# Early residual-projection evacuation on ScalarE: staging-buffer waits, and the schedule of the first histogram windows

A Trainium2 kernel in raw Bass, reviewed for correctness before it was run.

## The reference

~~~python
import numpy as np
import jax
import jax.numpy as jnp
def _softmax(x, axis=-1):
    return jax.nn.softmax(x, axis=axis)
def _gelu(x):
    return jax.nn.gelu(x, approximate=True)
def _silu(x):
    return jax.nn.silu(x)
def _sigmoid(x):
    return jax.nn.sigmoid(x)
def _layernorm(x, axis=-1, eps=1e-05):
    m = jnp.mean(x, axis=axis, keepdims=True)
    v = jnp.var(x, axis=axis, keepdims=True)
    return (x - m) / jnp.sqrt(v + eps)
def _scatter_add(tgt, idx, src, axis=0):
    return tgt.at[idx].add(src)
def _segment_sum(src, seg, n):
    return jax.ops.segment_sum(src, seg, n)
kernel_name = 'mk_gnn_ffn_d1_gnn_r8_72ebfb'
def setup_inputs(seed: int=0):
    np.random.seed(seed)
    _w = jnp.asarray
    def _rec_inputs():
        import jax
        import jax.numpy as jnp
        _gk = jax.random.key(seed)
        x = -0.000364 + 1 * jax.random.normal(jax.random.fold_in(_gk, 1), (1250, 768), jnp.float32)
        src = jax.random.randint(jax.random.fold_in(_gk, 2), (40000,), 0, 1250, jnp.int32)
        dst = jax.random.randint(jax.random.fold_in(_gk, 3), (40000,), 0, 1250, jnp.int32)
        _o = jnp.argsort(dst, stable=True)
        src = src[_o]
        dst = dst[_o]
        return (x, src, dst)
    x, src, dst = _rec_inputs()
    def _L0_gnn_setup():
        import jax, jax.numpy as jnp
        import numpy as np
        N_NODES = 2500
        N_EDGES = 20000
        IN_DIM = 768
        HID = 256
        HEADS = 4
        OUT_DIM = 768
        LN_EPS = 1e-05
        def _add_self_loops(edge_index, n):
            loop = jnp.arange(n, dtype=edge_index.dtype)
            return jnp.concatenate([edge_index, jnp.stack([loop, loop])], axis=1)
        def gat_conv(x, edge_index, W, a_src, a_dst, bias, heads, out_ch, concat):
            n = x.shape[0]
            ei = _add_self_loops(edge_index, n)
            src, dst = (ei[0], ei[1])
            xl = (x @ W).reshape(n, heads, out_ch)
            alpha_src = jnp.einsum('nhc,hc->nh', xl, a_src)
            alpha_dst = jnp.einsum('nhc,hc->nh', xl, a_dst)
            e = jax.nn.leaky_relu(alpha_src[src] + alpha_dst[dst], 0.2)
            m = jax.ops.segment_max(e, dst, num_segments=n)
            e = jnp.exp(e - m[dst])
            s = jax.ops.segment_sum(e, dst, num_segments=n)
            alpha = e / (s[dst] + 1e-16)
            msg = xl[src] * alpha[:, :, None]
            out = jax.ops.segment_sum(msg, dst, num_segments=n)
            out = out.reshape(n, heads * out_ch) if concat else out.mean(axis=1)
            return out + bias
        def layer_norm(x, g, b):
            mu = jnp.mean(x, axis=-1, keepdims=True)
            var = jnp.var(x, axis=-1, keepdims=True)
            return (x - mu) * jax.lax.rsqrt(var + LN_EPS) * g + b
        key = jax.random.key(seed)
        ks = jax.random.split(key, 16)
        s = 0.02
        HC = HID * HEADS
        return {'x': jax.random.normal(ks[0], (N_NODES, IN_DIM), jnp.float32), 'edge_index': jax.random.randint(ks[1], (2, N_EDGES), 0, N_NODES, jnp.int64 if jax.config.jax_enable_x64 else jnp.int32), 'W1': jax.random.normal(ks[2], (IN_DIM, HC), jnp.float32) * s, 'a_src1': jax.random.normal(ks[3], (HEADS, HID), jnp.float32) * s, 'a_dst1': jax.random.normal(ks[4], (HEADS, HID), jnp.float32) * s, 'b1': jnp.zeros((HC,), jnp.float32), 'g1': jnp.ones((HC,), jnp.float32), 'be1': jnp.zeros((HC,), jnp.float32), 'Wr1': jax.random.normal(ks[5], (IN_DIM, HC), jnp.float32) * s, 'br1': jnp.zeros((HC,), jnp.float32), 'W2': jax.random.normal(ks[6], (HC, OUT_DIM), jnp.float32) * s, 'a_src2': jax.random.normal(ks[7], (1, OUT_DIM), jnp.float32) * s, 'a_dst2': jax.random.normal(ks[8], (1, OUT_DIM), jnp.float32) * s, 'b2': jnp.zeros((OUT_DIM,), jnp.float32), 'g2': jnp.ones((OUT_DIM,), jnp.float32), 'be2': jnp.zeros((OUT_DIM,), jnp.float32), 'Wr2': jax.random.normal(ks[9], (HC, OUT_DIM), jnp.float32) * s, 'br2': jnp.zeros((OUT_DIM,), jnp.float32)}
    _L0_gnn_all = _L0_gnn_setup()
    _L0_gnn_in = {k: v for k, v in _L0_gnn_all.items() if k in ('W1', 'a_src1', 'a_dst1', 'b1', 'g1', 'be1', 'Wr1', 'br1', 'W2', 'a_src2', 'a_dst2', 'b2', 'g2', 'be2', 'Wr2', 'br2')}
    del _L0_gnn_all
    def _L0_ffn_setup():
        import jax, jax.numpy as jnp
        import numpy as np
        E = 8
        K = 2
        D = 768
        I = 384
        B, S = (2, 256)
        key = jax.random.key(seed)
        ks = jax.random.split(key, 8)
        x = jax.random.normal(ks[0], (B, S, D), dtype=jnp.float32)
        W1 = jax.random.normal(ks[1], (E, D, I), dtype=jnp.float32) * 0.02
        b1 = jnp.zeros((E, I), dtype=jnp.float32)
        W2 = jax.random.normal(ks[2], (E, I, D), dtype=jnp.float32) * 0.02
        b2 = jnp.zeros((E, D), dtype=jnp.float32)
        Wr = jax.random.normal(ks[3], (D, E), dtype=jnp.float32) * 0.02
        br = jnp.zeros((E,), dtype=jnp.float32)
        return {'x': x, 'W1': W1, 'b1': b1, 'W2': W2, 'b2': b2, 'Wr': Wr, 'br': br}
    _L0_ffn_all = _L0_ffn_setup()
    _L0_ffn_in = {k: v for k, v in _L0_ffn_all.items() if k in ('W1', 'b1', 'W2', 'b2', 'Wr', 'br')}
    del _L0_ffn_all
    return {'x': x, 'src': src, 'dst': dst, 'L0_gnn_W1': _L0_gnn_in['W1'], 'L0_gnn_a_src1': _L0_gnn_in['a_src1'], 'L0_gnn_a_dst1': _L0_gnn_in['a_dst1'], 'L0_gnn_b1': _L0_gnn_in['b1'], 'L0_gnn_g1': _L0_gnn_in['g1'], 'L0_gnn_be1': _L0_gnn_in['be1'], 'L0_gnn_Wr1': _L0_gnn_in['Wr1'], 'L0_gnn_br1': _L0_gnn_in['br1'], 'L0_gnn_W2': _L0_gnn_in['W2'], 'L0_gnn_a_src2': _L0_gnn_in['a_src2'], 'L0_gnn_a_dst2': _L0_gnn_in['a_dst2'], 'L0_gnn_b2': _L0_gnn_in['b2'], 'L0_gnn_g2': _L0_gnn_in['g2'], 'L0_gnn_be2': _L0_gnn_in['be2'], 'L0_gnn_Wr2': _L0_gnn_in['Wr2'], 'L0_gnn_br2': _L0_gnn_in['br2'], 'L0_ffn_W1': _L0_ffn_in['W1'], 'L0_ffn_b1': _L0_ffn_in['b1'], 'L0_ffn_W2': _L0_ffn_in['W2'], 'L0_ffn_b2': _L0_ffn_in['b2'], 'L0_ffn_Wr': _L0_ffn_in['Wr'], 'L0_ffn_br': _L0_ffn_in['br']}
def reference(x, src, dst, L0_gnn_W1, L0_gnn_a_src1, L0_gnn_a_dst1, L0_gnn_b1, L0_gnn_g1, L0_gnn_be1, L0_gnn_Wr1, L0_gnn_br1, L0_gnn_W2, L0_gnn_a_src2, L0_gnn_a_dst2, L0_gnn_b2, L0_gnn_g2, L0_gnn_be2, L0_gnn_Wr2, L0_gnn_br2, L0_ffn_W1, L0_ffn_b1, L0_ffn_W2, L0_ffn_b2, L0_ffn_Wr, L0_ffn_br):
    import jax
    import jax.numpy as jnp
    def _L0_gnn_ref(x, edge_index, W1, a_src1, a_dst1, b1, g1, be1, Wr1, br1, W2, a_src2, a_dst2, b2, g2, be2, Wr2, br2):
        import jax, jax.numpy as jnp
        import numpy as np
        N_NODES = 2500
        N_EDGES = 20000
        IN_DIM = 768
        HID = 256
        HEADS = 4
        OUT_DIM = 768
        LN_EPS = 1e-05
        def _add_self_loops(edge_index, n):
            loop = jnp.arange(n, dtype=edge_index.dtype)
            return jnp.concatenate([edge_index, jnp.stack([loop, loop])], axis=1)
        def gat_conv(x, edge_index, W, a_src, a_dst, bias, heads, out_ch, concat):
            n = x.shape[0]
            ei = _add_self_loops(edge_index, n)
            src, dst = (ei[0], ei[1])
            xl = (x @ W).reshape(n, heads, out_ch)
            alpha_src = jnp.einsum('nhc,hc->nh', xl, a_src)
            alpha_dst = jnp.einsum('nhc,hc->nh', xl, a_dst)
            e = jax.nn.leaky_relu(alpha_src[src] + alpha_dst[dst], 0.2)
            m = jax.ops.segment_max(e, dst, num_segments=n)
            e = jnp.exp(e - m[dst])
            s = jax.ops.segment_sum(e, dst, num_segments=n)
            alpha = e / (s[dst] + 1e-16)
            msg = xl[src] * alpha[:, :, None]
            out = jax.ops.segment_sum(msg, dst, num_segments=n)
            out = out.reshape(n, heads * out_ch) if concat else out.mean(axis=1)
            return out + bias
        def layer_norm(x, g, b):
            mu = jnp.mean(x, axis=-1, keepdims=True)
            var = jnp.var(x, axis=-1, keepdims=True)
            return (x - mu) * jax.lax.rsqrt(var + LN_EPS) * g + b
        h0 = x
        h = gat_conv(x, edge_index, W1, a_src1, a_dst1, b1, HEADS, HID, True)
        h = layer_norm(h, g1, be1)
        h = jax.nn.relu(h)
        h = h + (h0 @ Wr1 + br1)
        h1 = h
        h = gat_conv(h, edge_index, W2, a_src2, a_dst2, b2, 1, OUT_DIM, False)
        h = layer_norm(h, g2, be2)
        h = h + (h1 @ Wr2 + br2)
        return h
    def _L0_ffn_ref(x, W1, b1, W2, b2, Wr, br):
        import jax, jax.numpy as jnp
        import numpy as np
        E = 8
        K = 2
        D = 768
        I = 384
        B, S = (2, 256)
        Bv, Sv, Dv = x.shape
        xf = x.reshape(-1, Dv)
        logits = xf @ Wr + br
        gates = jax.nn.softmax(logits, axis=-1)
        top_g, top_i = jax.lax.top_k(gates, K)
        out = jnp.zeros_like(xf)
        for e in range(E):
            w_e = jnp.sum(top_g * (top_i == e), axis=-1)
            h = jax.nn.gelu(xf @ W1[e] + b1[e], approximate=False)
            y = h @ W2[e] + b2[e]
            out = out + w_e[:, None] * y
        return out.reshape(Bv, Sv, Dv)
    edge_index = jnp.stack([src, dst])
    x = x + _L0_gnn_ref(_layernorm(x, axis=-1), edge_index, L0_gnn_W1, L0_gnn_a_src1, L0_gnn_a_dst1, L0_gnn_b1, L0_gnn_g1, L0_gnn_be1, L0_gnn_Wr1, L0_gnn_br1, L0_gnn_W2, L0_gnn_a_src2, L0_gnn_a_dst2, L0_gnn_b2, L0_gnn_g2, L0_gnn_be2, L0_gnn_Wr2, L0_gnn_br2)
    x = x + _L0_ffn_ref(_layernorm(x, axis=-1)[None], L0_ffn_W1, L0_ffn_b1, L0_ffn_W2, L0_ffn_b2, L0_ffn_Wr, L0_ffn_br)[0]
    return x
_drawn_inputs = setup_inputs
def setup_inputs(seed=0):
    import zlib
    import numpy as np
    out = dict(_drawn_inputs(seed))
    spreads = {'L0_gnn_b1': (0.0, 0.1),
     'L0_gnn_g1': (1.0, 0.2),
     'L0_gnn_be1': (0.0, 0.1),
     'L0_gnn_br1': (0.0, 0.1),
     'L0_gnn_b2': (0.0, 0.1),
     'L0_gnn_g2': (1.0, 0.2),
     'L0_gnn_be2': (0.0, 0.1),
     'L0_gnn_br2': (0.0, 0.1),
     'L0_ffn_b1': (0.0, 0.8),
     'L0_ffn_b2': (0.0, 0.422),
     'L0_ffn_br': (0.0, 0.486)}
    factors = {'L0_gnn_a_dst1': 5.346, 'L0_gnn_a_src2': 2.683, 'L0_gnn_a_dst2': 5.381}
    for name, (base, spread) in spreads.items():
        noise = np.random.default_rng([zlib.crc32(name.encode()), seed]).standard_normal(out[name].shape)
        drawn = base * np.exp(spread * noise) if base else spread * noise
        out[name] = jnp.asarray(drawn.astype(out[name].dtype))
    for name, factor in factors.items():
        out[name] = (out[name] * factor).astype(out[name].dtype)
    return out
~~~

## The kernel before

This version failed with a data race:

~~~text
RaceCondition: Single-core race (core 0)
WRITE(RW2X) without proper synchronization with prior op READ(RW2X) which is DVE instruction #20, but this WRITE is only synchronized with DVE instructions through #15.
Prior Instruction I-738 : DVE TensorScalarPtr wait:S[dve_own]>=12 out=[dt.float32@RW2X_set+11468:[[22568, 50], [1, 320]]] in=[dt.float32@RW2X_set+11148:[[22568, 50], [1, 320]], -1000, dt.float32@RW2X_set+10124:[[22568, 50], [1, 320]]] op0=AluOpType.mult reverse0=False op1=AluOpType.add reverse1=False apply_transpose=False is_tensor_scalar_addr=False is_scalar_tensor_tensor=True is_tensor_tensor_scan=False negate_second_output=False  update:S[dve_own]++1
Current Instruction I-7478 : ACT TensorCopy wait:S[res1_done]>=1 out=[dt.float32@RW2X_set+10124:[[22568, 125], [1, 512]]] in=[dt.float32@PSA_set:[[4096, 125], [1, 512]]]  update:S[res1_kept]++1
~~~

Parts that the change does not touch are left out, as marked.

~~~python
from contextlib import ExitStack
import numpy as np
import concourse.bass as bass
from concourse import mybir
F32 = mybir.dt.float32
BF16 = mybir.dt.bfloat16
I32 = mybir.dt.int32
U32 = mybir.dt.uint32
I16 = mybir.dt.int16
U16 = mybir.dt.uint16
ALU = mybir.AluOpType
ACT = mybir.ActivationFunctionType
AX = mybir.AxisListType.X
ds = bass.ds
N, D = 1250, 768
TP, NT = 125, 10
H, HC = 4, 256
C1 = H * HC
NE = 40000
EG, CG, EK = 80, 4, 125
NCH = EG * CG
GC = 8
WD, NW = 25, 50
OB = 5
PW, NP = 2 * WD, NW // 2
MT = -(-NCH // GC)
R0 = 6
WIN = (2, 2, 2, 2, 2, 2, 3, 3, 3, 2)
# ... lines 29 to 31 left out
E, FI = 8, 384
KF = FI // 128
CAP = 1280
XR = D + 1 + E
NONE = 1 << 20
NEG = -1.0e30
EPS = 1e-5
SLOPE = 0.2
MAGIC = 12582912.0
CHUNKS = [(0, 4), (4, 4), (8, 2)]
XW = HC + 1
D2 = D // 2
DW = D2 + 1
HN = N // 2
HT = NT // 2
PASSES = 2 * H
EBUF = 4
LM = (5 * 512, 2 * 512)
# ... lines 50 to 52 left out
PAIR = ((0, 1), (2, 4), (5, 6))
ROUTE = (9, 18, 26, 34, 43, 51, 60, 69, 78)
# ... lines 55 to 68 left out
def gnn_ffn(nc, x, src, dst, W1, a_src1, a_dst1, b1, g1, be1, Wr1, br1, W2, a_src2, a_dst2, b2, g2, be2, Wr2,
            br2, F1, fb1, F2, fb2, Fr, fbr, out):
    res1_d = nc.dram_tensor("res1_d", (NT, TP, C1), F32, kind="Internal").ap()
    xr_d = nc.dram_tensor("xr_d", (NT, TP, D), F32, kind="Internal").ap()
    adm_d = nc.dram_tensor("adm_d", (2, H, NT, TP), F32, kind="Internal").ap()
    xs_d = nc.dram_tensor("xs_d", (E * CAP, XR), F32, kind="Internal").ap()
    out_t = out.rearrange("(t p) d -> t p d", p=TP)
    with ExitStack() as ctx:
        def region(name, words):
            return ctx.enter_context(nc.sbuf_tensor(name, [128, words], F32))
        def sem(name):
            return ctx.enter_context(nc.semaphore(name))
        RX = region("RX", NT * D)
        RW1 = region("RW1", KD * (W1C + C1))
        RC = region("RC", NT * N // 2)
        RW2X = region("RW2X", K1 * X2 + NT * H * XW)
        RW2 = RW2X[:, 0:K1 * X2]
        RXL = RW2X[:, K1 * X2:K1 * X2 + NT * H * XW]
        RB = region("RB", 3 * C1 + 16)
        RK = region("RK", 1276)
# ... lines 89 to 211 left out
        WE = KD * FI + KF * D
        WRING = 4
# ... lines 214 to 241 left out
        TR = 4
# ... lines 243 to 249 left out
        PSA = ctx.enter_context(nc.psum_tensor("PSA", [128, 8 * 512], F32))
# ... lines 251 to 283 left out
        hist_kept = sem("hist_kept")
        res1_stored = sem("res1_stored")
        ones_ready = sem("ones_ready")
        asb_done = sem("asb_done")
# ... lines 288 to 384 left out
        def _(sp):
# ... lines 386 to 404 left out
            for t in range(R0 // 2):
                sp.wait_ge(res1_kept, 2 * t + 2)
                rows(sp, res1_d[t], rst_e[t % 2], res1_stored)
            for t in range(NT):
                sp.wait_ge(dense_act, 3 * t + 3)
                zero_rows(xs_d, t)
            for t in range(R0 // 2, NT):
                sp.wait_ge(res1_kept, 2 * t + 2)
                rows(sp, res1_d[t], rst, res1_stored)
            sp.wait_ge(res1_stored, 32 * NT)
            sp.wait_ge(admT_ready, 1)
            sp.dma_start(adm_d.rearrange("q h t d -> (q h t) d"), admT).then_inc(adm_stored, 16)
# ... lines 417 to 626 left out
        def _(dve):
# ... lines 628 to 698 left out
            def wa1_sums():
                dve.wait_ge(ld_a, 32)
                for i in range(2 * H * KD):
                    kk, m, h = i // (2 * H), i // H % 2, i % H
                    if kk == 0 and m == 0 and h % 2 == 0:
                        dve.wait_ge(ld_w1[h // 2], 16)
                    if i >= 3:
# ... lines 706 to 901 left out
            def d_top(t):
                b = t % 2
                dve.wait_ge(router_done, t + 1)
                own.link(v.tensor_tensor(lgk[:, b, :], ps[7][0:TP, 256:264], fbr_bc, ALU.add))
                v.memset(pause, 0.0)
                own.link(v.max(mx8, lgk[:, b, :]))
                v.memset(pause, 0.0)
                own.link(v.max_index(ix8, mx8, lgk[:, b, :]))
                own.link(v.tensor_copy(ixf, ix8))
                v.tensor_scalar(oh[:, 0, :], iota8, ixf[:, 0:1], None, ALU.is_equal)
                own.link(v.tensor_scalar(oh[:, 1, :], iota8, ixf[:, 1:2], None, ALU.is_equal))
                v.tensor_tensor(ohs, oh[:, 0, :], oh[:, 1, :], ALU.add).then_inc(top_ready, 1)
                v.tensor_scalar(nmx[:, b:b + 1], mx8[:, 0:1], -1.0, None, ALU.mult).then_inc(gate_arg, 1)
            def d_pos(t):
                b = t % 2
                dve.wait_ge(rank_done, t + 1)
                own.link(v.tensor_tensor(posn, ps[7][0:TP, 272:280], base8, ALU.add))
                own.link(v.tensor_tensor(acum, acum, ohs, ALU.add))
                for m in range(2):
                    own.link(v.tensor_tensor(jnk8, oh[:, m, :], posn, ALU.mult))
                    own.link(v.tensor_reduce(posf[:, m:m + 1], jnk8, AX, ALU.add))
                dve.wait_ge(gate_exp, t + 1)
                own.link(v.reciprocal(gsum[:, b:b + 1], gsum[:, b:b + 1]))
                v.tensor_scalar(xfr[b][:, D + 1:XR], gex[:, b, :], gsum[:, b:b + 1], None, ALU.mult)
                v.tensor_copy(xfr[b][:, D:D + 1].bitcast(I32), tok[:, t:t + 1])
                v.tensor_copy(pos_all[:, t, :], posf).then_inc(pos_ready, 1)
                dve.wait_ge(pos_ready, t + 1)
            dve.wait_ge(ld_d, 32)
            dve.wait_ge(ld_wr, 32)
            for t in range(NT):
                d_norm(t)
                if t:
                    d_top(t - 1)
                d_x1(t)
                if t:
                    d_pos(t - 1)
                d_xf(t)
            d_top(NT - 1)
            d_pos(NT - 1)
            dve.wait_ge(count_done, 1)
            own.link(v.tensor_copy(cnt_f, ps[7][0:1, 0:8]))
            own.link(v.tensor_scalar(n_f, cnt_f, 1.0 / 128, 127.0 / 128 - 0.498, ALU.mult, ALU.add))
            own.link(v.tensor_scalar(n_f, n_f, MAGIC, -MAGIC, ALU.add, ALU.add))
            own.link(v.tensor_scalar(n_f[:, 0:1], n_f[:, 0:1], 1.0, None, ALU.max))
            own.link(v.tensor_tensor_scan(incl, one8, n_f, 0.0, ALU.mult, ALU.add))
            own.link(v.tensor_scalar(jump, n_f, -128.0, float(CAP), ALU.mult, ALU.add))
            own.link(v.tensor_tensor(past, iota32[:, :, None].to_broadcast([1, 32, E - 1]),
                                     incl[:, None, 0:E - 1].to_broadcast([1, 32, E - 1]), ALU.is_ge))
            own.link(v.tensor_tensor(hops, past, jump[:, None, 0:E - 1].to_broadcast([1, 32, E - 1]), ALU.mult))
            v.tensor_reduce(slot_f[:, 0, :], past, AX, ALU.add)
            own.link(v.tensor_reduce(slot_f[:, 1, :], hops, AX, ALU.add))
            own.link(v.scalar_tensor_tensor(slot_f[:, 1, :], iota32, 128.0, slot_f[:, 1, :], ALU.mult, ALU.add))
            own.link(v.tensor_scalar(slot_f[:, 1, :], slot_f[:, 1, :], float(E * CAP - 128), None, ALU.min))
            own.link(v.tensor_tensor(hops, past, n_f[:, None, 0:E - 1].to_broadcast([1, 32, E - 1]), ALU.mult))
            own.link(v.tensor_reduce(slot_f[:, 3, :], hops, AX, ALU.add))
            own.link(v.tensor_scalar(slot_f[:, 3, :], slot_f[:, 3, :], 1.0, 16.0, ALU.max, ALU.mult))
            own.link(v.tensor_copy(slot_f[:, 2, 0:8], incl))
            own.link(v.tensor_scalar(slot_f[:, 2, 8:9], incl[:, 7:8], -1.0, None, ALU.add))
            v.tensor_copy(slot_i, slot_f).then_inc(slots_ready, 1)
            dve.wait_ge(slots_ready, 1)
            def expert(n):
                return dve.value_load(slot_i[0:1, 0, ds(n, 1)], min_val=0, max_val=E - 1)
            def add_b1(n):
                if isinstance(n, int) and n == 0:
                    e = 0
                else:
                    e = expert(n)
                dve.wait_ge(mm1_done, n + 1)
                if not (isinstance(n, int) and n == 0):
                    dve.wait_ge(h_turned, n)
                v.tensor_tensor(gb, ps[2][:, 0:FI], fb1_bc[:, ds(e * FI, FI)], ALU.add).then_inc(h_added, 1)
            def add_b2(n):
                dve.wait_ge(mm2_done, n + 1)
                dve.wait_ge(bias_ready, n + 1)
                dve.wait_ge(y_ready, n)
                for m in range(2):
                    last = v.scalar_tensor_tensor(ya[:, m * 384:(m + 1) * 384], ps[4 + m][:, 0:384], gate_now,
                                                  fb2g[:, m * 384:(m + 1) * 384], ALU.mult, ALU.add)
                last.then_inc(y_drained, 1)
                dve.wait_ge(y_drained, n + 1)
                dve.wait_ge(base_loaded, n * 16 + 16)
                dve.wait_ge(y_stored, n * 16)
                v.tensor_tensor(yb, ya, base, ALU.add).then_inc(y_ready, 1)
            dve.wait_ge(ld_fb, 32)
            total = dve.value_load(slot_i[0:1, 2, 7:8], min_val=1, max_val=27)
            add_b1(0)
            with dve.Fori(1, total) as n:
                add_b1(n)
                add_b2(n - 1)
            add_b2(dve.value_load(slot_i[0:1, 2, 8:9], min_val=0, max_val=26))
        @block.scalar
        def _(act):
            s = nc.scalar
            def xt_keep(t):
                act.wait_ge(xt_turned, t + 1)
                s.copy(xTt[t][:, 0:4, :].rearrange("p a b -> p (a b)"), ps[6][:, 0:4 * TP]).then_inc(xt_ready, 1)
                s.copy(xTt[t][:, 4:6, :].rearrange("p a b -> p (a b)"), ps[7][:, 0:2 * TP]).then_inc(xt_ready, 1)
            def dense_keep(t, c):
                act.wait_ge(dense_done, 3 * t + c + 1)
                if c == 0:
                    last = s.copy(xl[:, t, 0:2, 0:HC], r3(ps[0][0:TP, :], 2))
                elif c == 1:
                    last = s.copy(xl[:, t, 2, 0:HC], ps[1][0:TP, 0:HC])
                else:
                    s.copy(xl[:, t, 3, 0:HC], ps[4][0:TP, 0:HC])
                    last = s.copy(as_ad[:, t, :], ps[4][0:TP, HC:HC + 8])
                last.then_inc(dense_act, 1)
            def hist_keep(w):
                act.wait_ge(hist_done, w + 1)
                s.copy(cnt[:, :, w * PW:(w + 1) * PW], r3(ps[2 + w % 2][0:TP, 0:NT * PW], NT)).then_inc(hist_kept, 1)
            def norm(t):
                b = t % 2
                act.wait_ge(rstd_ready, t + 1)
                if t >= 2:
                    act.wait_ge(xt_turned, t - 1)
                s.activation(xn[b], xall[:, t, :], ACT.Identity, bias=nm2[:, b:b + 1],
                             scale=rs2[:, b:b + 1]).then_inc(xn_ready, 1)
            def res_keep(n):
                t, j = divmod(n, 2)
                act.wait_ge(res1_done, n + 1)
                if j == 0 and t in (2,):
                    act.wait_ge(res1_stored, 32 * (t - 1))
                if j == 0 and t > R0 // 2:
                    act.wait_ge(res1_stored, 32 * t)
                to = rst_e[t % 2] if n < R0 else rst
                s.copy(to[:, j * 512:(j + 1) * 512], ps[j][0:TP, :]).then_inc(res1_kept, 1)
            xt_keep(0)
            for t in range(R0 // 2):
                res_keep(2 * t)
                norm(t + 1)
                if t:
                    hist_keep(t - 1)
                res_keep(2 * t + 1)
                xt_keep(t + 1)
            hist_keep(1)
            w = 2
            for t in range(NT):
                dense_keep(t, 0)
                if t + 4 < NT:
                    norm(t + 4)
                hist_keep(w)
                dense_keep(t, 1)
                dense_keep(t, 2)
                if t + 4 < NT:
                    xt_keep(t + 4)
                for i in range(1, WIN[t]):
                    hist_keep(w + i)
                w += WIN[t]
            def mask(t):
                if t == 0:
                    act.wait_ge(hist_kept, NP)
                else:
                    act.wait_ge(lm_done, t)
                s.activation(lmt, cnt[:, :, t * TP:(t + 1) * TP], ACT.Relu, bias=ones[0:TP, 0:1],
                             scale=-1.0).then_inc(lmt_ready, 1)
            act.wait_ge(dense_act, 3 * NT)
            mask(0)
            res_keep(R0)
            res_keep(R0 + 1)
            for h in range(H):
                for c, (b0, nb) in enumerate(CHUNKS):
                    i = 3 * h + c
                    act.wait_ge(asb_done, i + 1)
                    s.copy(as_bc[:, h, b0 * TP:(b0 + nb) * TP], ps[2 + i % 3][0:TP, 0:nb * TP]).then_inc(asb_kept, 1)
                if h == 0:
                    mask(1)
            for t in range(1, NT):
                res_keep(R0 + t + 1)
                if t + 1 < NT:
                    mask(t + 1)
            res_keep(2 * NT - 3)
            def rrow_keep(c):
                act.wait_ge(rrow_done, c + 1)
                s.copy(rrow[0][:, c * 500:(c + 1) * 500], ps[5 + c % 3][0:TP, 0:500]).then_inc(rrow_kept, 1)
            def exps(p, m):
                h, i = p // 2, p * NT + m
                if m == 0 and p % 2 == 0:
                    if h:
                        act.wait_ge(rrow_loaded[h], 32)
                    else:
                        act.wait_ge(rrow_kept, 5)
                if i >= EBUF:
                    step_wait(act, i - EBUF)
                for q, bias in enumerate((as_ad[:, m, h:h + 1], as_sl[:, m, h:h + 1])):
                    r0 = (p % 2) * N + q * HN
                    last = s.activation(ering[:, i % EBUF, q], rrow[h][:, r0:r0 + HN], ACT.Exp, bias=bias)
                last.then_inc(exp_ready, 1)
            def hb_keep(p, i):
                n = HT * p + i
                act.wait_ge(tile_done, n + 1)
                s.copy(hb[:, (p % 2) * HT + i, p // 2, :], ps[n % 7][0:TP, 0:XW]).then_inc(hb_kept, 1)
            def h1_keep(t):
                for m in range(2):
                    act.wait_ge(h1_turned, 2 * t + m + 1)
                    s.copy(h1T[t % 3][:, 4 * m:4 * m + 4, :], r3(ps[5 + m][:, 0:4 * TP], 4)).then_inc(h1_kept, 1)
            def proj_keep(t):
                for m in range(2):
                    act.wait_ge(proj_done, 2 * t + m + 1)
                    s.copy(xl2[:, t, m, 0:D2], ps[m][0:TP, 0:D2]).then_inc(proj_kept, 1)
            for c in range(5):
                rrow_keep(c)
            res_keep(2 * NT - 2)
            act.wait_ge(adm_turned, 1)
            s.copy(admT, ps[7][0:2 * H * NT, 0:TP]).then_inc(admT_ready, 1)
            for i in range(EBUF):
                exps(0, i)
                if i == 0:
                    res_keep(2 * NT - 1)
            for p in range(PASSES):
                for m in range(NT):
                    if p * NT + m >= EBUF:
                        exps(p, m)
                    if p and m == 2:
                        for i in range(3):
                            hb_keep(p - 1, i)
                    if p and m in (3, 4):
                        hb_keep(p - 1, m)
            for i in range(HT):
                hb_keep(PASSES - 1, i)
            h1_keep(0)
            for t in range(NT):
                proj_keep(t)
                if t + 1 < NT:
                    h1_keep(t + 1)
            def mask2(t):
                if t >= 2:
                    act.wait_ge(lm2_done, t - 1)
                s.activation(lmt2[:, t % 2], cnt[:, :, t * TP:(t + 1) * TP], ACT.Relu, bias=ones[0:TP, 0:1],
                             scale=-1.0).then_inc(lmt2_ready, 1)
            act.wait_ge(h1_ready, NT)
            mask2(0)
            mask2(1)
            for c, (b0, nb) in enumerate(CHUNKS):
                act.wait_ge(asb2_done, c + 1)
                s.copy(as2_bc[:, b0 * TP:(b0 + nb) * TP], ps[c][0:TP, 0:nb * TP]).then_inc(asb2_kept, 1)
            for t in range(2, NT):
                mask2(t)
            for c in range(5):
                act.wait_ge(rrow2_done, c + 1)
                s.copy(r2row[:, c * 500:(c + 1) * 500], ps[RR2[c]][0:TP, 0:500]).then_inc(rrow2_kept, 1)
            act.wait_ge(rrow2_kept, 5)
            for m in range(NT):
                if m == NT - 1:
                    act.wait_ge(res2_done, NT)
                s.activation(p2[m], r2row[:, 0:N], ACT.Exp, bias=as2c[:, m:m + 1])
                if m:
                    act.wait_ge(exp2_joined, m)
                s.activation(e2b, r2row[:, N:2 * N], ACT.Exp, bias=as2_sl[:, m:m + 1]).then_inc(exp2_ready, 1)
            for t in range(NT):
                act.wait_ge(xf_turned, t + 1)
                s.copy(xfT[:, 0:4, :], r3(ps[3][:, 0:4 * TP], 4)).then_inc(xf_kept, 1)
                s.copy(xfT[:, 4:6, :], r3(ps[7][:, 0:2 * TP], 2)).then_inc(xf_kept, 1)
                act.wait_ge(gate_arg, t + 1)
                s.activation(gex[:, t % 2, :], lgk[:, t % 2, :], ACT.Exp, bias=nmx[:, t % 2:t % 2 + 1],
                             accum_out=gsum[:, t % 2:t % 2 + 1]).then_inc(gate_exp, 1)
# ... lines 1157 to 1160 left out
            def xs_keep(n):
                act.wait_ge(xs_turned, n + 1)
                if not (isinstance(n, int) and n == 0):
                    act.wait_ge(mm1_done, n)
                s.copy(xsT[:, 0:4, :], r3(ps[0][:, 0:512], 4)).then_inc(xs_kept, 1)
# ... lines 1166 to 1173 left out
            def bias2(n):
                e = act.value_load(slot_i[0:1, 0, ds(n, 1)], min_val=0, max_val=E - 1)
                at = act.snap(tg_at(n) + e + 1, min_val=1, max_val=TR * (1 + E) - 1)
                if not (isinstance(n, int) and n == 0):
                    act.wait_ge(y_drained, n)
                act.wait_ge(tg_kept, n + 1)
                s.copy(gate_now, tgr[:, ds(at, 1)]).then_inc(gate_set, 1)
                act.wait_ge(gate_set, n + 1)
                s.activation(fb2g, fb2_bc[:, ds(e * D, D)], ACT.Copy, scale=gate_now).then_inc(bias_ready, 1)
            def gelu(n):
                act.wait_ge(h_added, n + 1)
                s.activation(gb, gb, ACT.Gelu).then_inc(h_ready, 1)
            def h_keep(n):
                act.wait_ge(h_turned, n + 1)
                if not (isinstance(n, int) and n == 0):
                    act.wait_ge(mm2_done, n)
                s.copy(hT, r3(ps[3][:, 0:FI], KF)).then_inc(h_kept, 1)
            xs_keep(0)
            act.wait_ge(slots_ready, 1)
            total = act.value_load(slot_i[0:1, 2, 7:8], min_val=1, max_val=27)
            load_xs(1)
            gelu(0)
            xs_keep(1)
            load_xs(2)
            h_keep(0)
            with act.Fori(1, total) as n:
                gelu(n)
                bias2(n - 1)
                xs_keep(n + 1)
                load_xs(n + 2)
                h_keep(n)
            bias2(act.value_load(slot_i[0:1, 2, 8:9], min_val=0, max_val=26))
            act.wait_ge(xs_loaded, act.snap(total * 16 + 32))
            s.copy(pausea, one8[:, 0:1])
        @block.tensor
        def _(pe):
            mm = nc.tensor.matmul
            tr = nc.tensor.transpose
            idt = ident[0:TP, 0:TP]
            def turn_x(t):
                pe.wait_ge(xn_ready, t + 1)
                if t:
                    pe.wait_ge(xt_ready, 2 * t)
                for kk in range(KD):
                    last = tr(ps[6 + kk // 4][:, (kk % 4) * TP:(kk % 4 + 1) * TP], xn[t % 2][:, kk * 128:(kk + 1) * 128], idt)
                last.then_inc(xt_turned, 1)
            def res1(n):
                t, j = divmod(n, 2)
                if n < 2:
                    pe.wait_ge(ld_wr1[n], 16)
                else:
                    pe.wait_ge(res1_kept, n - 1)
                if n == R0:
                    pe.wait_ge(dense_act, 3 * NT)
                for kk in range(KD):
                    last = mm(ps[j][0:TP, :], xTt[t][:, kk, :], wr1s[:, kk, j * 512:(j + 1) * 512], start=(kk == 0),
                              stop=(kk == KD - 1))
                last.then_inc(res1_done, 1)
            def dense(t, c):
                bank, c0, c1 = ((0, 0, 2 * HC), (1, 2 * HC, 3 * HC), (4, 3 * HC, W1C))[c]
                if t:
                    pe.wait_ge(dense_act, 3 * t - 2 + c)
                elif c == 0:
                    pe.wait_ge(ld_w1[0], 16)
                    pe.wait_ge(res1_kept, R0 - 1)
                elif c == 1:
                    pe.wait_ge(ld_w1[1], 16)
                    pe.wait_ge(res1_kept, R0)
                else:
                    pe.wait_ge(wa1_ready, 1)
                for kk in range(KD):
                    last = mm(ps[bank][0:TP, 0:c1 - c0], xTt[t][:, kk, :], w1s[:, kk, c0:c1], start=(kk == 0),
                              stop=(kk == KD - 1))
                last.then_inc(dense_done, 1)
            def hist(w):
                if w >= 2:
                    pe.wait_ge(hist_kept, w - 1)
                bank = ps[2 + w % 2][0:TP, 0:NT * PW]
                mm(bank, zb[:, 0:TP], zb, start=True, stop=False, skip_group_check=True)
                for i in range(2):
                    n = 2 * w + i
                    b = n % OB
                    word = pe.value_load(tab_i[0:1, n:n + 1], min_val=512, max_val=(1 << 24) - 1)
                    trips = pe.snap((word >> 9) & 63).with_bounds(min_val=1, max_val=MT)
                    off = pe.snap(word >> 15).with_bounds(min_val=0, max_val=MT * NW // OB)
                    hp = r3(bank, NT)[:, :, i * WD:(i + 1) * WD]
                    with pe.Fori(0, trips) as r:
                        pe.wait_ge(onehot_ready[b], pe.snap(off + r + 1))
                        for c in range(GC):
                            last = mm(hp, ohq[:, b, c * TP:(c + 1) * TP], r3(ohk[:, b, c, :], NT), start=False,
                                      stop=False, skip_group_check=True)
                        last.then_inc(onehot_free[b], 1)
                d0 = w * PW
                for t in range(d0 // TP, (d0 + PW - 1) // TP + 1):
                    n0, n1 = max(d0, t * TP), min(d0 + PW, (t + 1) * TP)
                    last = mm(ps[2 + w % 2][0:TP, t * PW + n0 - d0:t * PW + n1 - d0], identb, identb[:, n0 - t * TP:n1 - t * TP],
                              start=False, stop=True, skip_group_check=True)
                last.then_inc(hist_done, 1)
            for b in range(OB):
                pe.sem_inc(onehot_free[b], 1)
            pe.wait_ge(ident_ready, 1)
            turn_x(0)
            pe.wait_ge(edges_ready, 1)
            for c in range(CG):
                tr(ps[4][0:TP, c * EG:(c + 1) * EG], e_q[:, c * EK:(c + 1) * EK], ident[0:EG, 0:EG])
                tr(ps[5][0:TP, c * EG:(c + 1) * EG], e_b[:, c * EK:(c + 1) * EK], ident[0:EG, 0:EG])
            for i in range(2 * CG):
                last = mm(ps[2 + i // CG][0:NW, i % CG * EG:(i % CG + 1) * EG], gbc[:, i, :], ident[0:EG, 0:EG], start=True,
                          stop=True)
            last.then_inc(edges_turned, 1)
            pe.wait_ge(xt_ready, 2)
            res1(0)
            pe.wait_ge(range_cols, 1)
            mm(ps[2][0:1, 0:NW], lhc[:, 0:1], ident[0:NW, 0:NW], start=True, stop=True)
            mm(ps[2][0:1, 64:64 + NW], lhc[:, 2:3], ident[0:NW, 0:NW], start=True, stop=True).then_inc(range_rows, 1)
            res1(1)
            pe.wait_ge(consts, 1)
            pe.wait_ge(table_ready, 1)
            turn_x(1)
            for t in range(1, R0 // 2):
                pe.wait_ge(xt_ready, 2 * t + 2)
                res1(2 * t)
                hist(t - 1)
                res1(2 * t + 1)
                turn_x(t + 1)
            hist(1)
            w = 2
            for t in range(NT):
                pe.wait_ge(xt_ready, 2 * t + 2)
                dense(t, 0)
                hist(w)
                dense(t, 1)
                dense(t, 2)
                if t + 4 < NT:
                    turn_x(t + 4)
                for i in range(1, WIN[t]):
                    hist(w + i)
                w += WIN[t]
            def spread(out, col):
                return mm(out, col.to_broadcast([TP, TP]), idt, start=True, stop=True)
            def mask_turn(t, lm0, src):
                for m in range(NT):
                    c0 = lm0 + m * TP
                    cut = min(TP, -c0 % 512)
                    for n0, n1 in ((0, cut), (cut, TP)):
                        if n1 > n0:
                            last = mm(PSA[0:TP, c0 + n0:c0 + n1], src[:, m, :], negib[:, n0:n1], start=True, stop=True)
                return last
            res1(R0)
            res1(R0 + 1)
            pe.wait_ge(xt_ready, 2 * NT)
            pe.wait_ge(hist_kept, NP)
            pe.wait_ge(lmt_ready, 1)
            mask_turn(0, LM[0], lmt).then_inc(lm_done, 1)
            for h in range(H):
                for c, (b0, nb) in enumerate(CHUNKS):
                    i = 3 * h + c
                    if i >= 3:
                        pe.wait_ge(asb_kept, i - 2)
                    for m in range(nb):
                        last = spread(ps[2 + i % 3][0:TP, m * TP:(m + 1) * TP], as_ad[:, b0 + m, h:h + 1])
                    last.then_inc(asb_done, 1)
            for t in range(1, NT):
                res1(R0 + t + 1)
                pe.wait_ge(lmt_ready, t + 1)
                if t == 1:
                    pe.wait_ge(asb_kept, 3 * H)
                else:
                    pe.wait_ge(max_step, H * (t - 1))
                mask_turn(t, LM[t % 2], lmt).then_inc(lm_done, 1)
            res1(2 * NT - 3)
            def rrow_turn(h, c):
                bank = 5 + c % 3
                if c >= 3:
                    pe.wait_ge(rrow_kept, c - 2)
                for n in range(4):
                    half, q, i = (4 * c + n) // 10, (4 * c + n) // 5 % 2, (4 * c + n) % 5
                    last = spread(ps[bank][0:TP, n * TP:(n + 1) * TP], adm[:, q, h, half * HT + i:half * HT + i + 1])
                last.then_inc(rrow_done, 1)
            def turn_h1(t):
                pe.wait_ge(h1_ready, t + 1)
                if t:
                    pe.wait_ge(h1_kept, 2 * t)
                else:
                    pe.wait_ge(hb_kept, HT * (PASSES - 1))
                for m in range(2):
                    for q in range(4):
                        last = tr(ps[5 + m][:, q * TP:(q + 1) * TP], hn[t % 2][:, (4 * m + q) * 128:(4 * m + q + 1) * 128], idt)
                    last.then_inc(h1_turned, 1)
            pe.wait_ge(adm_ready, 1)
            for c in range(5):
                rrow_turn(0, c)
            res1(2 * NT - 2)
            pe.wait_ge(rrow_kept, 3)
            tr(ps[7][0:2 * H * NT, 0:TP], adm.rearrange("p q h t -> p (q h t)"), idt).then_inc(adm_turned, 1)
            res1(2 * NT - 1)
            pe.wait_ge(res1_kept, 2 * NT)
            pe.wait_ge(ones_ready, 1)
            for p in range(PASSES):
                for m in range(NT):
                    pe.wait_ge(prob_ready, p * NT + m + 1)
                    for i in range(HT):
                        n = HT * p + i
                        if m == 0 and n in (5, 6):
                            pe.wait_ge(rrow_kept, 5)
                        if m == 0 and n >= 7:
                            pe.wait_ge(hb_kept, n - 6)
                        last = mm(ps[n % 7][0:TP, 0:XW], ering[:, (p * NT + m) % EBUF, 0, i * TP:(i + 1) * TP],
                                  xl[:, m, p // 2, :], start=(m == 0), stop=(m == NT - 1))
                        if m == NT - 1:
                            last.then_inc(tile_done, 1)
                    if m < NT - 1:
                        last.then_inc(row_step, 1)
            def proj(t):
                pe.wait_ge(h1_kept, 2 * t + 2)
                if t:
                    pe.wait_ge(proj_kept, 2 * t)
                else:
                    pe.wait_ge(hb_kept, HT * (PASSES - 1) + 2)
                for m in range(2):
                    for kk in range(K1):
                        last = mm(ps[m][0:TP, 0:D2], h1T[t % 3][:, kk, :], w2s[:, kk, m * D2:(m + 1) * D2], start=(kk == 0),
                                  stop=(kk == K1 - 1))
                    last.then_inc(proj_done, 1)
            def res2(t, i0, i1):
                if i0 == 0 and t:
                    pe.wait_ge(xr_ready, t)
                for i in range(i0, i1):
                    m, kk = divmod(i, K1)
                    if t == 0 and kk == 0:
                        pe.wait_ge(ld_wr2[m], 16)
                    last = mm(ps[RB2[m]][0:TP, 0:D2], h1T[t % 3][:, kk, :], wr2s[:, kk, m * D2:(m + 1) * D2], start=(kk == 0),
                              stop=(kk == K1 - 1))
                if i1 == 2 * K1:
                    last.then_inc(res2_done, 1)
            turn_h1(0)
            pe.wait_ge(ld_w2, 16)
            for t in range(NT):
                proj(t)
                if t + 1 < NT:
                    turn_h1(t + 1)
                if t == 1:
                    pe.wait_ge(hb_kept, HT * PASSES)
                if 1 <= t <= NT - 3:
                    res2(t - 1, 0, 2 * K1)
            pe.wait_ge(lmt2_ready, 1)
# ... lines 1420 to 1445 left out
            def d_row(t, m):
                pe.wait_ge(prob2_ready, m + 1)
                if m == 0 and t >= 3:
                    pe.wait_ge(norm2_done, t - 2)
                for c in range(2):
# ... lines 1451 to 1499 left out
            def xs_turn(n):
                pe.wait_ge(xs_loaded, 16 * (n + 1))
                if not (isinstance(n, int) and n == 0):
                    pe.wait_ge(xs_kept, 2 * n)
                for kk in range(KD):
                    last = tr(ps[kk // 4][:, (kk % 4) * 128:(kk % 4 + 1) * 128], xs[:, kk * 128:(kk + 1) * 128], ident)
                last.then_inc(xs_turned, 1)
            def mm1(n):
                e = 0 if isinstance(n, int) and n == 0 else expert(n)
                w0 = 0 if isinstance(n, int) and n == 0 else pe.snap((e % WRING) * WE, min_val=0, max_val=(WRING - 1) * WE)
                pe.wait_ge(w_ready, e + 1)
                pe.wait_ge(xs_kept, 2 * n + 2)
                if not (isinstance(n, int) and n == 0):
                    pe.wait_ge(h_added, n)
                for kk in range(KD):
# ... lines 1515 to 1517 left out
            def mm2(n):
                e = expert(n)
                w0 = pe.snap((e % WRING) * WE + KD * FI, min_val=0, max_val=WRING * WE)
                pe.wait_ge(h_kept, n + 1)
                if not (isinstance(n, int) and n == 0):
                    pe.wait_ge(y_drained, n)
                for kk in range(KF):
# ... lines 1525 to 1528 left out
            def h_turn(n):
                pe.wait_ge(h_ready, n + 1)
                if not (isinstance(n, int) and n == 0):
                    pe.wait_ge(h_kept, n)
                for kk in range(KF):
# ... lines 1534 to 1547 left out
_INS = ["x", "src", "dst", "L0_gnn_W1", "L0_gnn_a_src1", "L0_gnn_a_dst1", "L0_gnn_b1", "L0_gnn_g1", "L0_gnn_be1",
# ... lines 1549 to 1551 left out
def kernel(**inputs):
# ... lines 1553 to 1556 left out
    for name in _INS:
        a = np.ascontiguousarray(inputs[name])
        arrays[f"in_{name}"] = a
        args.append(nc.dram_tensor(f"in_{name}", a.shape, mybir.dt.from_np(a.dtype), kind="ExternalInput").ap())
    args.append(nc.dram_tensor("out_0", (N, D), F32, kind="ExternalOutput").ap())
# ... lines 1562 to 1565 left out
~~~

## The change

The first three node tiles have their residual projection computed early, the first of them while the edge tables are being built, and ScalarE evacuates each half from PSUM into one of two staging buffers in `RW2X`. The first evacuation now waits for `range_cols`, so VectorE has finished with the range scratch that shares those words. The third tile waits for the first tile's store before it takes buffer 0 again. With `R0 = 6` the early loop already covers histogram windows 0 and 1, so the extra `hist(1)` / `hist_keep(1)` pair after the loop is removed on both engines.

~~~diff
--- before.py
+++ after.py
@@ -1018,10 +1018,12 @@
                              scale=rs2[:, b:b + 1]).then_inc(xn_ready, 1)
             def res_keep(n):
                 t, j = divmod(n, 2)
                 act.wait_ge(res1_done, n + 1)
-                if j == 0 and t in (2,):
-                    act.wait_ge(res1_stored, 32 * (t - 1))
+                if n == 0:
+                    act.wait_ge(range_cols, 1)
+                if n == 4:
+                    act.wait_ge(res1_stored, 32)
                 if j == 0 and t > R0 // 2:
                     act.wait_ge(res1_stored, 32 * t)
                 to = rst_e[t % 2] if n < R0 else rst
                 s.copy(to[:, j * 512:(j + 1) * 512], ps[j][0:TP, :]).then_inc(res1_kept, 1)
@@ -1032,9 +1034,8 @@
                 if t:
                     hist_keep(t - 1)
                 res_keep(2 * t + 1)
                 xt_keep(t + 1)
-            hist_keep(1)
             w = 2
             for t in range(NT):
                 dense_keep(t, 0)
                 if t + 4 < NT:
@@ -1295,9 +1296,8 @@
                 res1(2 * t)
                 hist(t - 1)
                 res1(2 * t + 1)
                 turn_x(t + 1)
-            hist(1)
             w = 2
             for t in range(NT):
                 pe.wait_ge(xt_ready, 2 * t + 2)
                 dense(t, 0)
~~~

## The check

The check is the build for the chip, then a run in the instruction-level simulator with its race detector on. The run must end, and the outputs must be finite and agree with the reference within bounds. The ways it can end:

A. it passes
B. a data race: two accesses to the same memory (SBUF, PSUM or DRAM) that nothing orders, a PSUM bank conflict among them
C. a semaphore race: a wait that different increments can meet, or an increment or clear that is not ordered with a wait and can change what the wait sees
D. deadlock or hang: instructions wait on each other for ever, whether the build finds the cycle, the simulator stops, or the run times out
E. NaN or inf turns up in an output or on the way
F. wrong values: finite, but they differ from the reference by more than the check allows
G. a read of memory that was never written or still holds another tile's data, or an access out of bounds
H. the build refuses the kernel: no space, an operand or instruction that the hardware rules do not allow, or a check of the builder such as low-precision accumulation
I. the chip stops the program with an error

## The review, before the run

**Reported race.** ACT's `res_keep(0)` wrote `RW2X+10124..10635` while DVE #20 was reading `10124..10443`. ACT was ordered only through DVE #15. The new `act.wait_ge(range_cols, 1)` waits for the `lhc` columns, which PE transposes next. #20 looks like part of computing them, so the signal should come later. The DVE lines are hidden, so a later read of that scratch cannot be excluded.
- `res_keep(1)` needs `res1(1)`, which PE issues after its own `range_cols` wait.
- `res_keep(2)` onward comes after `table_ready`.

**Cycle from the new wait.** `range_cols` needs `edges_turned`, which PE signals before `res1(0)`. PE needs only `xt_ready` from ACT, and `xt_keep(0)` precedes `res_keep(0)`. No cycle is visible.

**Histogram counts.** The loop gives windows 0 and 1 at t=1 and t=2, and `WIN` sums to 23, so 25 = `NP`. The old extra `hist(1)` made 26. PE and ACT now agree. `hist(2)` waits for `hist_kept` 1, and banks 2 and 3 alternate correctly.

**`res1` sequence.** PE and ACT both run 0..5, 6, 7, 8..16, 17, 18, 19, which is 20 in all.
- `dense(0,0)` waits for `res1_kept` 5 and `dense(0,1)` for 6, which frees banks 0 and 1.
- `turn_x` covers 0..3, then 4..9, matching `norm` and `xt_keep`.

**Single `rst` buffer.** `res_keep(8)` waits for 128, exactly rows 0..3. Row 4 cannot be issued before `res_keep(9)`, so that threshold is exact. The same holds for later tiles.

**Buffer 0 reuse, the least trusted place.** `if n == 4: act.wait_ge(res1_stored, 32)` restates the old `32 * (t - 1)` at t=2. The earlier run stopped at `res_keep(0)`, so this wait was never shown to be good.
- SP runs `rows(sp, res1_d[t], rst_e[t % 2], res1_stored)` after only `sp.wait_ge(res1_kept, 2 * t + 2)`.
- Each call adds 32, presumably two DMAs of 16.
- ACT reaches `res_keep(4)` after `res_keep(3)`, when `res1_kept` is already 4, so row 1's stores may be in flight.
- Nothing makes SP see row 0 stored before it issues row 1. Four completions of 16 can therefore reach the counter while ACT waits for 32.
- One store from each row can meet the wait while row 0 is still being read from `rst_e[0]`.

The Trainium skill's "DMA: Bandwidth & Descriptors" says completion is not FIFO per issuing engine, and that two in-flight DMAs on one semaphore can satisfy a threshold early. In simulated time row 0 probably finishes well before row 1 is issued, but a detector that works by ordering does not use that timing.

Elsewhere the visible code avoids this pattern with `ld_w1[...]`, `ld_wr1[n]`, `ld_wr2[m]` and `rrow_loaded[h]`, or with thresholds equal to everything issued. A separate store semaphore per staging buffer would close it. So would an SP wait for 32 before row 1 is issued.

The forecast would be wrong if the detector treats DMAs of one issuing queue as completing in order. In that case 32 identifies row 0 and the data ordering is sound.

**Other risks.**
- PE needs `norm(3)`, through `turn_x(3)`, before `hist(2)`.
- The load of `wr2s` over the staging words must follow the last early store. That load is hidden.
- Shapes, dtypes and numerics are untouched. Removing the duplicate window makes the counts consistent.

Chances: A 0.34, B 0.12, C 0.40, D 0.07, E 0.01, F 0.03, G 0.01, H 0.01, I 0.01.
Forecast: C.

## The result

The version failed with a semaphore race.

~~~text
SemaphoreRace: Activation (I-7501) waits for semaphore $143 res1_stored >= 32, which can be met by SP (I-68) (incremented it to 16), SP (I-69) (incremented it to 32) and also by SP (I-71) (incremented it to 48), SP (I-72) (incremented it to 64): on hardware the wait may pass after either.
~~~

## The repair

A later version passed the same check. Against the failing version:

~~~diff
--- before.py
+++ after.py
@@ -398,18 +398,20 @@
             for j in range(2):
                 sp.dma_start(w1s[:, :, j * 512:(j + 1) * 512],
                              W1[:, j * 512:(j + 1) * 512].rearrange("(k p) c -> p k c", p=128)).then_inc(ld_w1[j], 16)
             def zero_rows(rows_d, i):
                 sp.dma_start(rows_d.rearrange("(p a) d -> p a d", p=128)[:, 8 * i:8 * i + 8, :],
                              zrow[:, None, :].to_broadcast([128, 8, XR])).then_inc(xs_zeroed, 16)
             sp.wait_ge(consts, 1)
             for t in range(R0 // 2):
                 sp.wait_ge(res1_kept, 2 * t + 2)
+                if t:
+                    sp.wait_ge(res1_stored, 32 * t)
                 rows(sp, res1_d[t], rst_e[t % 2], res1_stored)
             for t in range(NT):
                 sp.wait_ge(dense_act, 3 * t + 3)
                 zero_rows(xs_d, t)
             for t in range(R0 // 2, NT):
                 sp.wait_ge(res1_kept, 2 * t + 2)
                 rows(sp, res1_d[t], rst, res1_stored)
             sp.wait_ge(res1_stored, 32 * NT)
             sp.wait_ge(admT_ready, 1)
~~~

## Why

**The fault.** Two rows' stores count on one semaphore, and a wait for the first row's share can be met by the second row's. The waiter is ACT in `res_keep`:

`if n == 4:` / `act.wait_ge(res1_stored, 32)`

It is the only ACT wait on `res1_stored` with threshold 32 in the code shown. The other one, `32 * t` for `t > R0 // 2`, starts at 128. Tile 2 writes `rst_e[0]` again, so this wait is meant to show that row 0 has left that buffer.

The increments come from SP's early loop, which issues `rows(sp, res1_d[t], rst_e[t % 2], res1_stored)` after only `sp.wait_ge(res1_kept, 2 * t + 2)`. The tool gives two increments of 16 for each row. Counting from zero in SP order, I-68 and I-69 bring the semaphore to 16 and 32, so they are row 0. I-71 and I-72 bring it to 48 and 64, so they are row 1.

**The order of events.**
- Row 1 needs `res1_kept` at 4, which `res_keep(3)` supplies.
- On ACT, `res_keep(3)` precedes `res_keep(4)`. Row 1's stores may therefore be in flight when ACT reaches the wait for 32.
- Nothing makes SP see row 0 finished before it issues row 1. Any two of the four completions make 32, and they need not be row 0's two.
- Row 2 cannot join in. It needs `res1_kept` at 6, which comes only after `res_keep(4)` and `res_keep(5)`. The message accordingly names four instructions and no more.

**Not new.** The old lines `if j == 0 and t in (2,):` and `act.wait_ge(res1_stored, 32 * (t - 1))` gave the same threshold at the same place. The earlier run ended on the data race at the first evacuation, the one waiting for `res1_done>=1`, so it did not show this.

**The repair.** `if t:` / `sp.wait_ge(res1_stored, 32 * t)` holds SP before it issues the next row. At t=1 only row 0's 32 have been issued, so 32 there means exactly that row 0 is done. Row 1's increments are then ordered after the counter reached 32, and ACT's wait can be met by I-68 and I-69 only. This is a cure: it adds the missing order and does not merely restate the wait. The price is that one early row's stores can no longer overlap the next row's.

The t=2 trip, a wait for 64, is not needed for the reported message. Whether some hidden wait profits from it is not shown. SP's second loop stayed as it was: ACT's wait for 128 equals rows 0 to 3, and row 4 cannot be issued before `res_keep(9)`.

**Unrelated lines.** The `range_cols` wait and the removal of `hist(1)` and `hist_keep(1)` play no part in this failure. The repaired version is given as a diff against this one that leaves them in place, and it passed. The data race is therefore closed, and the histogram counts, the deadlock worry and the `wr2s` load named in the review are settled for that version.

**Not settled.** The body of `rows` is hidden, so which part of a row each DMA stores is unknown. A separate store semaphore for each staging buffer should also remove the ambiguity (not run).

## On a chip

It could do harm: the Trainium skill's "DMA: Bandwidth & Descriptors" reports that when two DMAs in flight share a semaphore, the later one's early engine completions can fill the earlier one's count. ACT would then write tile 2 into `rst_e[0]` while row 0 is still being stored, and `res1_d[0]` could hold mixed rows. By the code, row 1 is issued only after `hist(0)` and `res1(3)`, so row 0 has probably finished by then, but nothing shown measures that gap.

## The review in hindsight

The review chose C and named the right place. The deciding step was to ask what else may have been issued by the time of the wait: "ACT reaches `res_keep(4)` after `res_keep(3)`, when `res1_kept` is already 4, so row 1's stores may be in flight." From that it drew the four completions of 16 that the tool later listed.

It also saw that the edit to the line changed only its spelling, and that the earlier run had stopped too soon to vouch for it. One of its two suggested remedies, "an SP wait for 32 before row 1 is issued", is what the repair does.

It left open whether the detector treats DMAs of one queue as completing in order. The run answers that it does not. A small omission is that it never excluded row 2 from the same wait. The threshold `2 * t + 2`, which is 6 at t=2, does so in one line. Its remaining doubts about hidden lines were reasonable, and the later pass closed them.

## What to carry to other kernels

For every wait on a DMA semaphore, compute the most that can have been issued on it by the time the wait can pass. If that exceeds the threshold, and the excess was not held back until the earlier transfers had completed, the wait does not say which transfer finished, even when all of them come from one engine. Give each buffer in flight its own semaphore, or make the issuer wait until the count equals everything issued before it starts the next transfer. When a run stops at an early race, later waits remain unproven, and a rewrite that keeps the same threshold proves nothing more.
